# A change to a kernel

A Trainium2 kernel in raw Bass. Each change is traced through the code before it is run; then its result is given, and at the end why.

## The inputs

From the reference program:

~~~python
kernel_name = 'mk_early_fusion_d1_tok_img1024_r4_79979d'
~~~

The reference program's inputs, by name, type and shape:

~~~text
x: float32 [16, 3, 96, 96]
txt: float32 [16, 77, 256]
L0_tok_W: float32 [768, 256]
L0_tok_b: float32 [256]
L0_tok_cls_token: float32 [1, 1, 256]
L0_tok_pos_embedding: float32 [1, 37, 256]
L0_tok_gamma: float32 [256]
L0_tok_beta: float32 [256]
L0_attn_W_dq: float32 [128, 256]
L0_attn_W_uq: float32 [256, 128]
L0_attn_W_dkv: float32 [128, 256]
L0_attn_W_uk: float32 [256, 128]
L0_attn_W_uv: float32 [256, 128]
L0_attn_W_o: float32 [256, 256]
L0_ffn_w_gate: float32 [1024, 256]
L0_ffn_w_up: float32 [1024, 256]
L0_ffn_w_down: float32 [256, 1024]
~~~

## The kernel

This version passes the check below. Parts that the changes do not touch are left out, as marked.

~~~python
from contextlib import ExitStack
import concourse.bass as bass
# ... lines 3 to 8 stand in the diff
P = 128
BATCH = 16
PAIRS = BATCH // 2
PATCH = 16
SIDE = 6
NPATCH = SIDE * SIDE
IMG = NPATCH + 1
TXT = 77
T = IMG + TXT
E = 256
EK = E // P
PK = 3 * PATCH * PATCH // P
B_AT = 64
ROWS = B_AT + IMG
HEADS = 16
# ... lines 24 to 29 stand in the diff
EPS = 1e-5
TINY = 1e-5
QMAX = 127.0
# ... lines 33 to 39 stand in the diff
        def psum(name, shape):
            return ctx.enter_context(nc.psum_tensor(name, shape, F32))
        def sem(name):
            return ctx.enter_context(nc.semaphore(name))
# ... lines 44 to 51 stand in the diff
        bet = sb("bet", [P, E])
        dq_sb = sb("dq_sb", [P, E])
        uqT_sb = sb("uqT_sb", [P, E])
        dkvT_sb = sb("dkvT_sb", [P, EK, LAT])
# ... lines 56 to 65 stand in the diff
        wg = sb("wg", [P, EK, INNER], BF16)
        wu = sb("wu", [P, EK, INNER], BF16)
        wd = sb("wd", [P, IK, E], BF16)
# ... lines 69 to 72 left out
        w_inv = sb("w_inv", [P, 4])
        w_fac = sb("w_fac", [P, 4])
# ... lines 75 to 80 stand in the diff
        e_mv = sb("e_mv", [P, 2])
        e_ve = sb("e_ve", [P, 1])
        e_rs = sb("e_rs", [P, 1])
        a_st = sb("a_st", [P, 2, 6])
        a_mv = sb("a_mv", [P, 2, 2])
# ... lines 86 to 99 stand in the diff
        f_mv = sb("f_mv", [P, 2])
        f_ve = sb("f_ve", [P, 1])
        f_rs = sb("f_rs", [P, 1])
        fx = sb("fx", [P, E])
        fq = sb("fq", [P, E])
        fqb = sb("fqb", [P, E], BF16)
# ... lines 106 to 114 left out
        res = sb("res", [P, 2, E])
        S_ps = psum("S_ps", [P, GROUPS, 512])
        G_ps = psum("G_ps", [P, 512])
        U_ps = psum("U_ps", [P, 512])
        M0 = psum("M0", [P, 512])
        M1 = psum("M1", [P, 512])
# ... lines 121 to 127 stand in the diff
        ld_attn = sem("ld_attn")
        ld_ffn = sem("ld_ffn")
        ld_txt = sem("ld_txt")
        ld_pat = sem("ld_pat")
        stored = sem("stored")
        set_dve = sem("set_dve")
        set_pool = sem("set_pool")
# ... lines 135 to 140 stand in the diff
        wsum = sem("wsum")
# ... lines 142 to 147 stand in the diff
        s_emv = sem("s_emv")
# ... lines 149 to 155 left out
        s_ave = sem("s_ave")
# ... lines 157 to 177 stand in the diff
        s_h2 = sem("s_h2")
# ... lines 179 to 195 left out
        s_hT_ps = sem("s_hT_ps")
# ... lines 197 to 203 stand in the diff
        block = ctx.enter_context(nc.Block())
        @block.sync
        def _(sp):
            sp.dma_start(pat[:], patches[0]).then_inc(ld_pat, 16)
            sp.dma_start(w_emb[:], tok_w.rearrange("(k p) e -> p k e", p=P)).then_inc(ld_tok, 16)
            sp.dma_start(ident[:], identity).then_inc(ld_const, 16)
            sp.dma_start(dq_sb[:], w_dq).then_inc(ld_attn, 16)
            sp.dma_start(uqT_sb[:], w_uqT).then_inc(ld_attn, 16)
            sp.dma_start(dkvT_sb[:], w_dkvT.rearrange("(k p) e -> p k e", p=P)).then_inc(ld_attn, 16)
            sp.dma_start(uk_sb[:], w_uk.rearrange("(k p) e -> p k e", p=P)).then_inc(ld_attn, 16)
            sp.dma_start(uv_sb[:], w_uv.rearrange("(k p) e -> p k e", p=P)).then_inc(ld_attn, 16)
            sp.dma_start(oT_sb[:], w_oT.rearrange("(k p) e -> p k e", p=P)).then_inc(ld_attn, 16)
            sp.dma_start(wg_f[:].rearrange("p (k e) -> p k e", k=EK),
                         w_gateT.rearrange("(k p) e -> p k e", p=P)).then_inc(ld_ffn, 16)
            sp.dma_start(wu_f[:].rearrange("p (k e) -> p k e", k=EK),
                         w_upT.rearrange("(k p) e -> p k e", p=P)).then_inc(ld_ffn, 16)
# ... lines 220 to 226 stand in the diff
                sp.wait_ge(s_res, i * 2 + 1)
                sp.dma_start(out[bass.ds(i * 2, 1)].rearrange("o t e -> (o t) e"), res[0:T, 0])\
                    .then_inc(stored, 16)
                sp.wait_ge(s_res, i * 2 + 2)
                o = out[bass.ds(i * 2 + 1, 1)].rearrange("o t e -> (o t) e")
                sp.dma_start(o[IMG:IMG + B_AT], res[0:B_AT, 1]).then_inc(stored, 16)
                sp.dma_start(o[0:IMG], res[B_AT:ROWS, 1]).then_inc(stored, 16)
                sp.dma_start(o[ROWS:T], res[ROWS:T, 1]).then_inc(stored, 16)
            load_patches(1)
            load_patches(2)
            with sp.Fori(1, PAIRS - 2) as i:
                load_patches(i + 2)
                store(i - 1)
            for i in range(PAIRS - 2, PAIRS + 1):
                store(i - 1)
            sp.wait_ge(stored, PAIRS * 64)
        @block.gpsimd
        def _(pool):
            pool.memset(tokbias[:], 0.0).then_inc(zero_rows, 1)
# ... lines 246 to 255 stand in the diff
                pool.wait_ge(s_eve, i + 1)
                pool.tensor_tensor(e_rs[0:ROWS], e_ve[0:ROWS], nhalf[0:ROWS, 0:1], ALU.pow).then_inc(s_ers, 1)
            def ln1(i):
                pool.wait_ge(s_amv, i * 2 + 2)
                pool.tensor_tensor(a_ve[0:T], a_mv[0:T, :, 1], eps_t[0:T], ALU.add).then_inc(s_ave, 1)
                pool.wait_ge(s_ave, i + 1)
                pool.tensor_tensor(a_rs[0:T], a_ve[0:T], nhalf[0:T], ALU.pow).then_inc(s_ars, 1)
            def ln2(i, x):
                pool.wait_ge(s_fmv, i * 2 + x + 1)
                pool.tensor_tensor(f_ve[0:T], f_mv[0:T, 1:2], eps_t[0:T, 0:1], ALU.add).then_inc(s_fve, 1)
                pool.wait_ge(s_fve, i * 2 + x + 1)
# ... lines 267 to 277 stand in the diff
                iteration(i)
            ln2(PAIRS - 2, 0)
            ln2(PAIRS - 2, 1)
            ln2(PAIRS - 1, 0)
            ln2(PAIRS - 1, 1)
        @block.scalar
        def _(act):
# ... lines 285 to 290 stand in the diff
                act.dma_start(tokbias[at + 1:at + IMG],
                              tok_b.rearrange("(o e) -> o e", o=1).broadcast_to([NPATCH, E])).then_inc(ld_row, 16)
                act.dma_start(posrow[at:at + IMG], pos[0]).then_inc(ld_row, 16)
            act.dma_start(gam[:], gamma.rearrange("(o e) -> o e", o=1).broadcast_to([P, E])).then_inc(ld_tok, 16)
            act.dma_start(bet[:], beta.rearrange("(o e) -> o e", o=1).broadcast_to([P, E])).then_inc(ld_tok, 16)
            hp = h[:].rearrange("p (i x) e -> p i x e", x=2)
            tp = txt.rearrange("(i x) t e -> t i x e", x=2)
# ... lines 298 to 321 stand in the diff
                         M0[0:T].rearrange("p (x h d) -> p x h d", x=2, h=HEADS)).then_inc(s_v, 1)
            def exp(i, x):
# ... lines 324 to 330 stand in the diff
                for n in range(2):
                    c = (i * 2 + x) * 2 + n
                    act.wait_ge(s_gu_ps, c + 1)
                    act.activation(th[0:T, n], G_ps[0:T], ACT.Tanh, scale=xs[0:T, 2:3]).then_inc(s_th, 1)
            def evac_hT(i, x):
                act.wait_ge(s_hT_ps, i * 2 + x + 1)
                act.copy(hT[:].rearrange("p k t -> p (k t)"), fT_ps[:, 0:IK * T]).then_inc(s_hT, 1)
# ... lines 338 to 372 stand in the diff
                dve.wait_ge(s_emb_ps, i + 1)
                dve.tensor_tensor(emb[0:ROWS], emb_ps[0:ROWS], tokbias[0:ROWS], ALU.add).then_inc(s_emb, 1)
                dve.wait_ge(ld_txt, N_TXT)
                dve.wait_ge(s_emb, i + 1)
                dve.bn_stats(e_st[0:ROWS], emb[0:ROWS]).then_inc(s_est, 1)
                dve.wait_ge(ld_txt, N_TXT)
                dve.wait_ge(s_est, i + 1)
                dve.bn_aggr(e_mv[0:ROWS], e_st[0:ROWS]).then_inc(s_emv, 1)
            def embed_norm(i):
                dve.wait_ge(s_ers, i + 1)
                dve.tensor_scalar(embn[0:ROWS], emb[0:ROWS], e_mv[0:ROWS, 0:1], e_rs[0:ROWS, 0:1],
                                  ALU.subtract, ALU.mult).then_inc(s_embn, 1)
                dve.wait_ge(s_embn, i + 1)
                dve.tensor_tensor(emb[0:ROWS], embn[0:ROWS], gam[0:ROWS], ALU.mult).then_inc(s_embg, 1)
                dve.wait_ge(s_embg, i + 1)
                for x, at in ((0, 0), (1, B_AT)):
                    dve.tensor_tensor(hrow(i, x, at, at + IMG), emb[at:at + IMG], bet[at:at + IMG],
                                      ALU.add).then_inc(s_h[x], 1)
            def ln1_stats(i):
                for x in range(2):
                    dve.wait_ge(ld_txt, N_TXT)
                    dve.wait_ge(s_h[x], i + 1)
                    dve.bn_stats(a_st[0:T, x], hrow(i, x)).then_inc(s_ast[x], 1)
                for x in range(2):
                    dve.wait_ge(ld_txt, N_TXT)
                    dve.wait_ge(s_ast[x], i + 1)
                    dve.bn_aggr(a_mv[0:T, x], a_st[0:T, x]).then_inc(s_amv, 1)
            def ln1_norm(i):
                dve.wait_ge(s_ars, i + 1)
                if i is not 0:
                    dve.wait_ge(s_xnT_ps, i)
# ... lines 404 to 432 stand in the diff
                dve.wait_ge(s_rsum, i * 2 + x + 1)
                dve.tensor_tensor(y[0:T].rearrange("p (h d) -> p h d", h=HEADS), Y_ps[0:T, :, 0:HS],
                                  rsum[0:T].rearrange("p (h o) -> p h o", o=1).broadcast_to([T, HEADS, HS]),
                                  ALU.mult).then_inc(s_y, 1)
                dve.wait_ge(s_y, i * 2 + x + 1)
                dve.tensor_tensor(hrow(i, x), hrow(i, x), y[0:T], ALU.add).then_inc(s_h2, 1)
            def ln2_stats(i, x):
                n = i * 2 + x
                dve.wait_ge(ld_txt, N_TXT)
                dve.wait_ge(s_h2, n + 1)
                dve.bn_stats(f_st[0:T], hrow(i, x)).then_inc(s_fst, 1)
                dve.wait_ge(ld_txt, N_TXT)
                dve.wait_ge(s_fst, n + 1)
                dve.bn_aggr(f_mv[0:T], f_st[0:T]).then_inc(s_fmv, 1)
            def ffn_in(i, x):
                n = i * 2 + x
                dve.wait_ge(s_frs, n + 1)
                dve.tensor_scalar(fx[0:T], hrow(i, x), f_mv[0:T, 0:1], f_rs[0:T, 0:1],
                                  ALU.subtract, ALU.mult).then_inc(s_fx, 1)
# ... lines 452 to 457 left out
                dve.tensor_scalar(xs[0:T, 2:3], xs[0:T, 1:2], w_fac[0:T, 0:1], None, ALU.mult).then_inc(s_xs, 1)
                dve.tensor_scalar(xs[0:T, 3:4], xs[0:T, 1:2], xs[0:T, 1:2], w_fac[0:T, 1:2],
                                  ALU.mult, ALU.mult).then_inc(s_xs, 1)
                dve.wait_ge(s_xs, n * 6 + 3)
                dve.tensor_scalar(xs[0:T, 5:6], xs[0:T, 4:5], QMAX, None, ALU.mult).then_inc(s_xs, 1)
                dve.wait_ge(s_xs, n * 6 + 6)
                dve.tensor_scalar(fq[0:T], fx[0:T], xs[0:T, 5:6], MAGIC, ALU.mult, ALU.add).then_inc(s_fq, 1)
                dve.wait_ge(s_fq, n + 1)
                dve.tensor_scalar(fqb[0:T], fq[0:T], MAGIC, None, ALU.subtract).then_inc(s_fqb, 1)
# ... lines 467 to 469 left out
            def gate_up(i, x):
                for n in range(2):
                    c = (i * 2 + x) * 2 + n
                    dve.wait_ge(s_th, c + 1)
                    dve.scalar_tensor_tensor(ga[0:T, n], th[0:T, n], 1.0, G_ps[0:T], ALU.add, ALU.mult)\
                        .then_inc(s_ga, 1)
                    dve.wait_ge(s_ga, c + 1)
                    dve.tensor_tensor(hid[0:T, n * HALF:(n + 1) * HALF], ga[0:T, n], U_ps[0:T],
                                      ALU.mult).then_inc(s_hid, 1)
            def hidden_scale(i, x):
# ... lines 480 to 483 left out
                dve.tensor_scalar(hs[0:T, 1:2], hs[0:T, 0:1], xs[0:T, 3:4], TINY, ALU.mult, ALU.max).then_inc(s_hs, 1)
# ... lines 485 to 487 left out
                dve.tensor_scalar(hs[0:T, 4:5], hs[0:T, 2:3], xs[0:T, 3:4], QMAX, ALU.mult, ALU.mult).then_inc(s_hs, 1)
                dve.tensor_scalar(hs[0:T, 5:6], hs[0:T, 1:2], w_fac[0:T, 2:3], None, ALU.mult).then_inc(s_hs, 1)
            def hidden_int(i, x):
                n = i * 2 + x
                dve.wait_ge(s_hq, n + 1)
                dve.tensor_scalar(hqb[0:T], hq[0:T], MAGIC, None, ALU.subtract).then_inc(s_hqb, 1)
            def ffn_out(i, x):
# ... lines 495 to 497 left out
                if i is not 0:
                    dve.wait_ge(stored, i * 64)
# ... lines 500 to 511 stand in the diff
            dve.wait_ge(wsum, 1)
            dve.tensor_scalar(w_mean[:, 0:3], M0[:, 0:3], 1.0 / (E * INNER), TINY, ALU.mult, ALU.max).then_inc(wscale, 1)
            dve.wait_ge(wscale, 1)
            dve.reciprocal(w_inv[:, 0:3], w_mean[:, 0:3]).then_inc(wscale, 1)
            dve.tensor_scalar(w_fac[:, 0:1], w_mean[:, 0:1], 0.5 / QMAX, None, ALU.mult).then_inc(wscale, 1)
# ... lines 517 to 523 stand in the diff
                dve.tensor_scalar(w[:], w[:], w_inv[:, n:n + 1], MAGIC, ALU.mult, ALU.add).then_inc(wstep, 1)
                dve.wait_ge(wstep, 2 * n + 1)
                dve.tensor_scalar(flat, w[:], MAGIC, 1.0, ALU.subtract, ALU.min).then_inc(wstep, 1)
                dve.wait_ge(wstep, 2 * n + 2)
# ... lines 528 to 553 stand in the diff
                ffn_in(i - 1, 1)
                hidden_int(i - 1, 0)
                if not last:
                    embed_norm(i + 1)
                evac_fxT(i - 1, 1)
# ... lines 559 to 569 stand in the diff
                ffn_out(i - 1, 1)
                if not last:
                    ln1_norm(i + 1)
            with dve.Fori(1, PAIRS - 1) as i:
                iteration(i)
            iteration(PAIRS - 1, last=True)
            def ffn(i, x):
# ... lines 577 to 580 left out
                hidden_int(i, x)
                ffn_out(i, x)
            ffn(PAIRS - 1, 0)
            ln2_stats(PAIRS - 1, 1)
            ffn(PAIRS - 1, 1)
        @block.tensor
        def _(pe):
# ... lines 588 to 622 stand in the diff
                    pe.wait_ge(s_prob, (i * 2 + x) * 2)
# ... lines 624 to 677 stand in the diff
                pe.wait_ge(s_fqb, n + 1)
                if not (i is 0 and x == 0):
                    pe.wait_ge(s_hT, n)
                for k in range(EK):
                    mm = pe.transpose(fT_ps[:, k * T:(k + 1) * T], fqb[0:T, k * P:(k + 1) * P], ident_h[0:T, 0:T])
                mm.then_inc(s_fxT_ps, 1)
            def gate_up(i, x, n):
                c = (i * 2 + x) * 2 + n
                if n == 0:
                    pe.wait_ge(s_fxT, i * 2 + x + 1)
                    if not (i is 0 and x == 0):
# ... lines 689 to 691 left out
                for ps, w in ((G_ps, wg), (U_ps, wu)):
                    for k in range(EK):
                        mm = pe.matmul(ps[0:T], fxT[:, k], w[:, k, n * HALF:(n + 1) * HALF],
                                       start=k == 0, stop=k == EK - 1)
                mm.then_inc(s_gu_ps, 1)
            def transpose_hid(i, x):
                pe.wait_ge(s_hqb, i * 2 + x + 1)
                for k in range(IK):
                    mm = pe.transpose(fT_ps[:, k * T:(k + 1) * T], hqb[0:T, k * P:(k + 1) * P], ident_h[0:T, 0:T])
                mm.then_inc(s_hT_ps, 1)
            def down(i, x):
                pe.wait_ge(s_hT, i * 2 + x + 1)
                for k in range(IK):
                    mm = pe.matmul(D_ps[0:T], hT[:, k], wd[:, k], start=k == 0, stop=k == IK - 1)
                mm.then_inc(s_d_ps, 1)
            pe.wait_ge(ld_const, N_CONST)
            pe.wait_ge(ld_attn, N_ATTN)
            for o in range(EK):
                pe.matmul(M0[:, o * E:(o + 1) * E], dq_sb[:, o * P:(o + 1) * P], uqT_sb[:], start=True, stop=True)
# ... lines 711 to 729 stand in the diff
            pe.wait_ge(s_v, 1)
            pe.matmul(M0[:, 0:3], ones[:], w_abs[:, 0:3], start=True, stop=True).then_inc(wsum, 1)
# ... lines 732 to 761 stand in the diff
                values(i, 0)
# ... lines 763 to 775 stand in the diff
            iteration(PAIRS - 1, last=True)
            for x in range(2):
                transpose_fx(PAIRS - 1, x)
                gate_up(PAIRS - 1, x, 0)
                gate_up(PAIRS - 1, x, 1)
                transpose_hid(PAIRS - 1, x)
                down(PAIRS - 1, x)
def kernel(x, txt, L0_tok_W, L0_tok_b, L0_tok_cls_token, L0_tok_pos_embedding, L0_tok_gamma, L0_tok_beta,
# ... lines 784 to 786 left out
    import numpy as np
    import concourse.bacc as bacc
    from concourse.bass_utils import run_bass_kernel_spmd as run
    img = np.asarray(x).reshape(PAIRS, 2, 3, SIDE, PATCH, SIDE, PATCH).transpose(0, 1, 2, 4, 6, 3, 5)
    img = img.reshape(PAIRS, 2, PK, P, NPATCH).transpose(0, 3, 2, 1, 4)
    patches = np.zeros((PAIRS, P, PK, ROWS), img.dtype)
    patches[..., 1:IMG] = img[:, :, :, 0]
    patches[..., B_AT + 1:ROWS] = img[:, :, :, 1]
    order = np.arange(T)
    order_b = np.concatenate([order[IMG:IMG + B_AT], order[0:IMG], order[ROWS:T]])
    masks = np.zeros((P, P + 4 * T), ml_dtypes.bfloat16)
    masks[:, 0:P] = np.eye(P)
    for n, o in enumerate((order, order_b)):
        m = np.where(o[None, :] > o[:, None], NEG, 0.0)
# ... lines 801 to 818 stand in the diff
    args = {k: nc.dram_tensor(k, v.shape, mybir.dt.from_np(v.dtype), kind="ExternalInput").ap()
            for k, v in arrays.items()}
    out = nc.dram_tensor("out", (BATCH, T, E), F32, kind="ExternalOutput").ap()
# ... lines 822 to 824 left out
~~~

## The check

Each version is built for the chip and then run in the instruction-level simulator with its race detector on. The run must end, and the outputs must be finite and agree with the reference within bounds. A version can fail by a data race, a semaphore race, a deadlock, NaN or inf, wrong values, a read of memory that it has not written, or a refusal by the build. The simulator fills memory that was never written with NaN and refuses most reads of bytes that still belong to an earlier tile.

## Change 1, to the kernel above

~~~diff
--- before.py
+++ after.py
@@ -3,6 +3,7 @@
 from concourse import mybir
 F32 = mybir.dt.float32
 BF16 = mybir.dt.bfloat16
+F32R = mybir.dt.float32r
 ALU = mybir.AluOpType
 ACT = mybir.ActivationFunctionType
 AX_X = mybir.AxisListType.X
@@ -24,6 +25,8 @@
 HS = E // HEADS
 LAT = 128
 GROUPS = 4
+VC = 32
+PASSES = ((0, 0), (0, 1), (1, 0))
 INNER = 1024
 IK = INNER // P
 HALF = INNER // 2
@@ -33,7 +36,7 @@
 MAGIC = 1.5 * 2.0 ** 23
 NEG = -1e30
 def fusion_kernel(nc, patches, txt, tok_w, tok_b, cls, pos, gamma, beta, w_dq, w_uqT, w_dkvT, w_uk,
-                  w_uv, w_oT, w_gateT, w_upT, w_downT, identity, masks, head_cols, out):
+                  w_uv, w_oT, w_gateT, w_upT, w_downT, identity, masks, head_cols, ones_rows, out):
     with ExitStack() as ctx:
         def sb(name, shape, dt=F32):
             return ctx.enter_context(nc.sbuf_tensor(name, shape, dt))
@@ -44,8 +47,15 @@
         ident = sb("ident", [P, P])
         ident_h = sb("ident_h", [P, P], BF16)
         mask_sb = sb("mask_sb", [P, 4, T], BF16)
-        hcol = sb("hcol", [P, 8])
+        hcol = sb("hcol", [P, 2])
+        sel_f = sb("sel_f", [P, T])
+        sel = sb("sel", [P, T], F32R)
         w_emb = sb("w_emb", [P, PK, E])
+        w_emb_s = [sb(f"w_emb_{n}", [P, PK, E], F32R) for n in ("hi", "lo")]
+        dkvT_s = [sb(f"dkvT_{n}", [P, EK, LAT], F32R) for n in ("hi", "lo")]
+        wq_s = [sb(f"wq_{n}", [P, EK, E], F32R) for n in ("hi", "lo")]
+        k_eff_s = [sb(f"k_eff_{n}", [P, E], F32R) for n in ("hi", "lo")]
+        v_eff_s = [sb(f"v_eff_{n}", [P, E], F32R) for n in ("hi", "lo")]
         tokbias = sb("tokbias", [P, E])
         posrow = sb("posrow", [P, E])
         gam = sb("gam", [P, E])
@@ -56,10 +66,7 @@
         uk_sb = sb("uk_sb", [P, EK, LAT])
         uv_sb = sb("uv_sb", [P, EK, LAT])
         oT_sb = sb("oT_sb", [P, EK, E])
-        wq = sb("wq", [P, EK, E])
         wqT = sb("wqT", [P, EK, E])
-        k_eff = sb("k_eff", [P, E])
-        v_eff = sb("v_eff", [P, E])
         wg_f = sb("wg_f", [P, EK * INNER])
         wu_f = sb("wu_f", [P, EK * INNER])
         wd_f = sb("wd_f", [P, IK * E])
@@ -75,6 +82,7 @@
         nhalf = sb("nhalf", [P, 2])
         h = sb("h", [P, BATCH, E])
         pat = sb("pat", [P, PK, ROWS])
+        pat_s = [sb(f"pat_{n}", [P, PK, ROWS], F32R) for n in ("hi", "lo")]
         emb = sb("emb", [P, E])
         embn = sb("embn", [P, E])
         e_st = sb("e_st", [P, 6])
@@ -86,14 +94,16 @@
         a_ve = sb("a_ve", [P, 2])
         a_rs = sb("a_rs", [P, 2])
         xn = sb("xn", [P, 2, E])
-        xnT = sb("xnT", [P, EK, 2 * T])
-        ckvT = sb("ckvT", [P, 2 * T])
-        qT = sb("qT", [P, 2, EK, 2 * T])
-        kT = sb("kT", [P, 2, EK, 2 * T])
-        vone = sb("vone", [P, 2, HEADS, HS + 1])
-        nmax = sb("nmax", [P, EK, 2 * P])
-        qm = sb("qm", [P, 2, EK, T])
+        xnT_s = [sb(f"xnT_{n}", [P, EK, 2 * T], F32R) for n in ("hi", "lo")]
+        ckvT_s = [sb(f"ckvT_{n}", [P, 2 * T], F32R) for n in ("hi", "lo")]
+        qT_s = [sb(f"qT_{n}", [P, 2, EK, 2 * T], F32R) for n in ("hi", "lo")]
+        kT_s = [sb(f"kT_{n}", [P, EK, 2 * T], F32R) for n in ("hi", "lo")]
+        vone = sb("vone", [P, 2, HEADS, VC])
+        nmax = sb("nmax", [P, GROUPS, 4])
+        nmx = sb("nmx", [P, 4, P])
+        nmT = sb("nmT", [P, 4, T], F32R)
         prob = sb("prob", [P, GROUPS, 4, T])
+        yT = sb("yT", [P, 4, T])
         rsum = sb("rsum", [P, HEADS])
         y = sb("y", [P, E])
         f_st = sb("f_st", [P, 6])
@@ -121,7 +131,7 @@
         fT_ps = G_ps[:, :].bitcast(BF16)
         D_ps = U_ps[:, 0:E]
         emb_ps = M1[:, 0:E]
-        Y_ps = M0[:, 0:HEADS * (HS + 1)].rearrange("p (h d) -> p h d", h=HEADS)
+        Y_ps = M1[:].rearrange("p (h d) -> p h d", h=HEADS)
         ld_const = sem("ld_const")
         ld_tok = sem("ld_tok")
         ld_row = sem("ld_row")
@@ -135,6 +145,8 @@
         zero_rows = sem("zero_rows")
         wq_ps = sem("wq_ps")
         wq_sb = sem("wq_sb")
+        wt_split = sem("wt_split")
+        wt_lo = sem("wt_lo")
         keff_ps = sem("keff_ps")
         keff_sb = sem("keff_sb")
         wabs = sem("wabs")
@@ -142,6 +154,7 @@
         wscale = sem("wscale")
         wstep = sem("wstep")
         wternary = sem("wternary")
+        s_pat = [sem("s_pat_hi"), sem("s_pat_lo")]
         s_emb_ps = sem("s_emb_ps")
         s_emb = sem("s_emb")
         s_est = sem("s_est")
@@ -157,21 +170,24 @@
         s_ars = sem("s_ars")
         s_xn = sem("s_xn")
         s_xnT_ps = sem("s_xnT_ps")
-        s_xnT = sem("s_xnT")
+        s_xnT = [sem("s_xnT_hi"), sem("s_xnT_lo")]
         s_q_ps = sem("s_q_ps")
         s_ckv_ps = sem("s_ckv_ps")
-        s_ckv = sem("s_ckv")
-        s_q = sem("s_q")
+        s_ckv = [sem("s_ckv_hi"), sem("s_ckv_lo")]
+        s_q = [sem("s_q_hi"), sem("s_q_lo")]
         s_k_ps = sem("s_k_ps")
-        s_k = sem("s_k")
+        s_k = [sem("s_k_hi"), sem("s_k_lo")]
         s_v_ps = sem("s_v_ps")
         s_v = sem("s_v")
         s_s_ps = sem("s_s_ps")
         s_nmax = sem("s_nmax")
         s_nmT_ps = sem("s_nmT_ps")
-        s_qm = sem("s_qm")
+        s_nmx = sem("s_nmx")
+        s_nmT = sem("s_nmT")
         s_st_ps = sem("s_st_ps")
         s_prob = sem("s_prob")
+        s_yT_ps = sem("s_yT_ps")
+        s_yT = sem("s_yT")
         s_y_ps = sem("s_y_ps")
         s_rsum = sem("s_rsum")
         s_y = sem("s_y")
@@ -197,7 +213,7 @@
         s_hT = sem("s_hT")
         s_d_ps = sem("s_d_ps")
         s_res = sem("s_res")
-        N_CONST, N_TOK, N_ROW, N_ATTN, N_FFN, N_TXT = 64, 16, 96, 96, 48, 48
+        N_CONST, N_TOK, N_ROW, N_ATTN, N_FFN, N_TXT = 80, 48, 96, 96, 48, 48
         ZERO_ROWS = 2
         def hrow(i, x, a=0, b=T):
             return h[a:b, bass.ds(i * 2 + x, 1), :].rearrange("p o e -> p (o e)")
@@ -220,7 +236,8 @@
             sp.dma_start(wd_f[:].rearrange("p (k e) -> p k e", k=IK),
                          w_downT.rearrange("(k p) e -> p k e", p=P)).then_inc(ld_ffn, 16)
             def load_patches(i):
-                sp.wait_ge(s_emb_ps, i)
+                for part in s_pat:
+                    sp.wait_ge(part, i)
                 sp.dma_start(pat[:], patches[bass.ds(i, 1)].rearrange("o p k r -> (o p) k r"))\
                     .then_inc(ld_pat, 16)
             def store(i):
@@ -246,10 +263,15 @@
             pool.memset(posrow[:], 0.0).then_inc(zero_rows, 1)
             pool.memset(nhalf[:], -0.5).then_inc(set_pool, 1)
             pool.memset(ones[:], 1.0).then_inc(set_pool, 1)
-            pool.memset(nmax[:], 0.0).then_inc(set_pool, 1)
+            pool.memset(nmx[:], 0.0).then_inc(set_pool, 1)
             pool.memset(vone[:], 1.0).then_inc(set_pool, 1)
             pool.memset(eps_t[:], EPS).then_inc(set_pool, 1)
             pool.wait_ge(set_pool, 5)
+            def split_patches(i):
+                pool.wait_ge(s_pat[0], i + 1)
+                if i is not 0:
+                    pool.wait_ge(s_emb_ps, i)
+                pool.tensor_tensor(pat_s[1][:], pat[:], pat_s[0][:].bitcast(F32), ALU.subtract).then_inc(s_pat[1], 1)
             def embed(i):
                 pool.wait_ge(s_emv, i + 1)
                 pool.tensor_tensor(e_ve[0:ROWS], e_mv[0:ROWS, 1:2], eps_t[0:ROWS, 0:1], ALU.add).then_inc(s_eve, 1)
@@ -267,11 +289,14 @@
                 pool.tensor_tensor(f_rs[0:T], f_ve[0:T], nhalf[0:T, 0:1], ALU.pow).then_inc(s_frs, 1)
             def iteration(i):
                 ln2(i - 1, 0)
+                ln2(i - 1, 1)
+                split_patches(i + 1)
                 embed(i + 1)
-                ln2(i - 1, 1)
                 ln1(i + 1)
+            split_patches(0)
             embed(0)
             ln1(0)
+            split_patches(1)
             embed(1)
             ln1(1)
             with pool.Fori(1, PAIRS - 1) as i:
@@ -285,6 +310,7 @@
             act.dma_start(ident_h[:], masks[:, 0:P]).then_inc(ld_const, 16)
             act.dma_start(mask_sb[:], masks[:, P:P + 4 * T].rearrange("p (m t) -> p m t", m=4)).then_inc(ld_const, 16)
             act.dma_start(hcol[:], head_cols).then_inc(ld_const, 16)
+            act.dma_start(sel_f[:], ones_rows).then_inc(ld_const, 16)
             act.wait_ge(zero_rows, ZERO_ROWS)
             for at in (0, B_AT):
                 act.dma_start(tokbias[at:at + 1], cls[0]).then_inc(ld_row, 16)
@@ -298,24 +324,46 @@
             act.dma_start(hp[IMG:T, :, 0], tp[:, :, 0]).then_inc(ld_txt, 16)
             act.dma_start(hp[0:B_AT, :, 1], tp[0:B_AT, :, 1]).then_inc(ld_txt, 16)
             act.dma_start(hp[ROWS:T, :, 1], tp[B_AT:TXT, :, 1]).then_inc(ld_txt, 16)
+            def split_patches(i):
+                act.wait_ge(ld_pat, (i + 1) * 16)
+                if i is not 0:
+                    act.wait_ge(s_emb_ps, i)
+                act.copy(pat_s[0][:], pat[:]).then_inc(s_pat[0], 1)
+            split_patches(0)
+            act.wait_ge(ld_tok, N_TOK)
+            act.copy(w_emb_s[0][:], w_emb[:]).then_inc(wt_split, 1)
+            act.wait_ge(ld_const, N_CONST)
+            act.copy(sel[:], sel_f[:]).then_inc(wt_split, 1)
+            act.wait_ge(ld_attn, N_ATTN)
+            act.copy(dkvT_s[0][:], dkvT_sb[:]).then_inc(wt_split, 1)
             act.wait_ge(wq_ps, 1)
-            act.copy(wq[:].rearrange("p k e -> p (k e)"), M0[:]).then_inc(wq_sb, 1)
             act.copy(wqT[:].rearrange("p k e -> p (k e)"), M1[:]).then_inc(wq_sb, 1)
+            act.copy(wq_s[0][:].rearrange("p k e -> p (k e)"), M0[:]).then_inc(wt_split, 1)
             act.wait_ge(keff_ps, 1)
-            act.copy(k_eff[:], M0[:, 0:E]).then_inc(keff_sb, 1)
-            act.copy(v_eff[:], M0[:, E:2 * E]).then_inc(keff_sb, 1)
+            act.copy(k_eff_s[0][:], M1[:, 0:E]).then_inc(wt_split, 1)
+            act.copy(v_eff_s[0][:], M1[:, E:2 * E]).then_inc(wt_split, 1)
             def evac_xnT(i):
                 act.wait_ge(s_xnT_ps, i + 1)
-                act.copy(xnT[:].rearrange("p k t -> p (k t)"), M0[:, 0:EK * 2 * T]).then_inc(s_xnT, 1)
-            def evac_ckv_q(i):
+                act.copy(xnT_s[0][:].rearrange("p k t -> p (k t)"), M0[:, 0:EK * 2 * T]).then_inc(s_xnT[0], 1)
+            def evac_ckv(i):
                 act.wait_ge(s_ckv_ps, i + 1)
-                act.copy(ckvT[:], M0[:, 0:2 * T]).then_inc(s_ckv, 1)
+                act.copy(ckvT_s[0][:], M0[:, 0:2 * T]).then_inc(s_ckv[0], 1)
+            def evac_q(i):
                 act.wait_ge(s_q_ps, i + 1)
                 if i is not 0:
                     act.wait_ge(s_st_ps, (i * 2) * 2)
                 for odd in range(2):
-                    act.activation(qT[:, odd].rearrange("p k t -> p (k t)"), M1[:, 0:EK * 2 * T], ACT.Copy,
-                                   scale=hcol[:, odd:odd + 1]).then_inc(s_q, 1)
+                    act.activation(qT_s[0][:, odd].rearrange("p k t -> p (k t)"), M1[:, 0:EK * 2 * T], ACT.Copy,
+                                   scale=hcol[:, odd:odd + 1]).then_inc(s_q[0], 1)
+            def evac_k(i):
+                act.wait_ge(s_k_ps, i + 1)
+                act.copy(kT_s[0][:].rearrange("p k t -> p (k t)"), M1[:, 0:EK * 2 * T]).then_inc(s_k[0], 1)
+            def evac_max(i, x):
+                act.wait_ge(s_nmT_ps, i * 2 + x + 1)
+                act.copy(nmT[:].rearrange("p c t -> p (c t)"), M1[:, 0:4 * T]).then_inc(s_nmT, 1)
+            def evac_yT(i, x):
+                act.wait_ge(s_yT_ps, i * 2 + x + 1)
+                act.copy(yT[:].rearrange("p c t -> p (c t)"), M0[:, 0:4 * T]).then_inc(s_yT, 1)
             def evac_v(i):
                 act.wait_ge(s_v_ps, i + 1)
                 act.copy(vone[0:T, :, :, 0:HS],
@@ -324,7 +372,7 @@
                 for n in range(2):
                     act.wait_ge(s_st_ps, (i * 2 + x) * 2 + n + 1)
                     if not (i is 0 and x == 0):
-                        act.wait_ge(s_y_ps, i * 2 + x)
+                        act.wait_ge(s_yT_ps, i * 2 + x)
                     act.activation(prob[0:T, 2 * n:2 * n + 2].rearrange("p g c t -> p g (c t)"),
                                    S_ps[0:T, 2 * n:2 * n + 2, 0:4 * T], ACT.Exp).then_inc(s_prob, 1)
             def tanh(i, x):
@@ -338,35 +386,53 @@
             def quant(i, x):
                 act.wait_ge(s_hs, (i * 2 + x) * 5 + 4)
                 act.activation(hq[0:T], hid[0:T], ACT.Copy, scale=hs[0:T, 4:5], bias=MAGIC).then_inc(s_hq, 1)
-            def attn_front(i):
-                evac_xnT(i)
-                evac_ckv_q(i)
-                evac_v(i)
-            attn_front(0)
+            evac_xnT(0)
+            evac_ckv(0)
+            evac_q(0)
+            evac_k(0)
+            evac_v(0)
+            evac_max(0, 0)
             exp(0, 0)
+            split_patches(1)
+            evac_yT(0, 0)
+            evac_max(0, 1)
             exp(0, 1)
+            evac_yT(0, 1)
             def ffn(i, x):
                 tanh(i, x)
                 quant(i, x)
                 evac_hT(i, x)
-            def iteration(i):
+            def iteration(i, last=False):
                 evac_xnT(i)
-                evac_ckv_q(i)
+                evac_ckv(i)
+                evac_q(i)
                 tanh(i - 1, 0)
+                evac_k(i)
                 evac_v(i)
+                if not last:
+                    split_patches(i + 1)
+                evac_max(i, 0)
                 exp(i, 0)
                 quant(i - 1, 0)
                 evac_hT(i - 1, 0)
+                evac_yT(i, 0)
+                evac_max(i, 1)
                 tanh(i - 1, 1)
                 exp(i, 1)
                 quant(i - 1, 1)
                 evac_hT(i - 1, 1)
-            with act.Fori(1, PAIRS) as i:
+                evac_yT(i, 1)
+            with act.Fori(1, PAIRS - 1) as i:
                 iteration(i)
+            iteration(PAIRS - 1, last=True)
             ffn(PAIRS - 1, 0)
             ffn(PAIRS - 1, 1)
         @block.vector
         def _(dve):
+            def low(n, lo, whole, hi):
+                dve.wait_ge(wt_split, n)
+                dve.tensor_tensor(lo, whole, hi.bitcast(F32), ALU.subtract).then_inc(wt_lo, 1)
+            low(1, w_emb_s[1][:], w_emb[:], w_emb_s[0][:])
             dve.wait_ge(ld_row, N_ROW)
             dve.tensor_tensor(tokbias[0:ROWS], tokbias[0:ROWS], posrow[0:ROWS], ALU.add).then_inc(set_dve, 1)
             def embed_stats(i):
@@ -404,29 +470,41 @@
                 for x in range(2):
                     dve.tensor_scalar(xn[0:T, x], hrow(i, x), a_mv[0:T, x, 0:1], a_rs[0:T, x:x + 1],
                                       ALU.subtract, ALU.mult).then_inc(s_xn, 1)
-            def evac_k(i):
-                dve.wait_ge(s_k_ps, i + 1)
+            def low_xnT(i):
+                dve.wait_ge(s_xnT[0], i + 1)
+                dve.tensor_tensor(xnT_s[1][:].rearrange("p k t -> p (k t)"), M0[:, 0:EK * 2 * T],
+                                  xnT_s[0][:].bitcast(F32).rearrange("p k t -> p (k t)"),
+                                  ALU.subtract).then_inc(s_xnT[1], 1)
+            def low_ckv(i):
+                dve.wait_ge(s_ckv[0], i + 1)
+                dve.tensor_tensor(ckvT_s[1][:], M0[:, 0:2 * T], ckvT_s[0][:].bitcast(F32),
+                                  ALU.subtract).then_inc(s_ckv[1], 1)
+            def low_q(i):
                 for odd in range(2):
-                    dve.tensor_scalar(kT[:, odd].rearrange("p k t -> p (k t)"), M1[:, 0:EK * 2 * T],
-                                      hcol[:, 2 + odd:3 + odd], hcol[:, 4 + odd:5 + odd],
-                                      ALU.mult, ALU.add).then_inc(s_k, 1)
+                    dve.wait_ge(s_q[0], i * 2 + 2)
+                    dve.scalar_tensor_tensor(qT_s[1][:, odd].rearrange("p k t -> p (k t)"), M1[:, 0:EK * 2 * T],
+                                             hcol[:, odd:odd + 1],
+                                             qT_s[0][:, odd].bitcast(F32).rearrange("p k t -> p (k t)"),
+                                             ALU.mult, ALU.subtract).then_inc(s_q[1], 1)
+            def low_k(i):
+                dve.wait_ge(s_k[0], i + 1)
+                dve.tensor_tensor(kT_s[1][:].rearrange("p k t -> p (k t)"), M1[:, 0:EK * 2 * T],
+                                  kT_s[0][:].bitcast(F32).rearrange("p k t -> p (k t)"),
+                                  ALU.subtract).then_inc(s_k[1], 1)
             def row_max(i, x):
+                n = i * 2 + x
                 for j in range(GROUPS):
-                    dve.wait_ge(s_s_ps, (i * 2 + x) * 4 + j + 1)
-                    if j == 0 and not (i is 0 and x == 0):
-                        dve.wait_ge(s_nmT_ps, i * 2 + x)
-                    c = 32 * j + HS
-                    dve.tensor_reduce(nmax[0:T, :, c:c + P - HS + 1:P - HS],
-                                      S_ps[0:T, j, 0:4 * T].rearrange("p (b o k) -> p b o k", b=2, o=2),
+                    dve.wait_ge(s_s_ps, n * 4 + j + 1)
+                    dve.tensor_reduce(nmax[0:T, j], S_ps[0:T, j, 0:4 * T].rearrange("p (c k) -> p c k", c=4),
                                       AX_X, ALU.max, negate=True).then_inc(s_nmax, 1)
-            def add_max(i, x):
-                dve.wait_ge(s_nmT_ps, i * 2 + x + 1)
                 if not (i is 0 and x == 0):
-                    dve.wait_ge(s_st_ps, (i * 2 + x) * 2)
-                for odd in range(2):
-                    dve.tensor_tensor(qm[:, odd],
-                                      M1[:, 0:4 * T].rearrange("p (b o t) -> p b o t", b=2, o=2)[:, :, odd],
-                                      qT[:, odd, :, x * T:(x + 1) * T], ALU.add).then_inc(s_qm, 1)
+                    dve.wait_ge(s_nmT_ps, n)
+                dve.wait_ge(s_nmax, n * 4 + 4)
+                hi = nmx[0:T, :, 0:P - 31:32].rearrange("p c j -> p j c")
+                lo = nmx[0:T, :, 1:P - 30:32].rearrange("p c j -> p j c")
+                dve.tensor_copy(hi.bitcast(F32R), nmax[0:T]).then_inc(s_nmx, 1)
+                dve.wait_ge(s_nmx, n * 2 + 1)
+                dve.tensor_tensor(lo, nmax[0:T], hi, ALU.subtract).then_inc(s_nmx, 1)
             def attn_out(i, x):
                 dve.wait_ge(s_y_ps, i * 2 + x + 1)
                 dve.reciprocal(rsum[0:T], Y_ps[0:T, :, HS]).then_inc(s_rsum, 1)
@@ -500,12 +578,20 @@
                 dve.scalar_tensor_tensor(res[0:T, x], D_ps[0:T], hs[0:T, 5:6], hrow(i, x),
                                          ALU.mult, ALU.add).then_inc(s_res, 1)
             dve.wait_ge(set_dve, 1)
-            dve.wait_ge(ld_tok, 3 * 16)
+            dve.wait_ge(ld_tok, N_TOK)
+            low(3, dkvT_s[1][:], dkvT_sb[:], dkvT_s[0][:])
+            low(4, wq_s[1][:].rearrange("p k e -> p (k e)"), M0[:], wq_s[0][:].rearrange("p k e -> p (k e)"))
+            low(6, k_eff_s[1][:], M1[:, 0:E], k_eff_s[0][:])
+            low(6, v_eff_s[1][:], M1[:, E:2 * E], v_eff_s[0][:])
             embed_stats(0)
             embed_norm(0)
             dve.wait_ge(ld_txt, N_TXT)
             ln1_stats(0)
             ln1_norm(0)
+            low_xnT(0)
+            low_ckv(0)
+            low_q(0)
+            low_k(0)
             dve.wait_ge(ld_ffn, N_FFN)
             for n, w in enumerate((wg_f, wu_f, wd_f)):
                 dve.tensor_reduce(w_abs[:, n:n + 1], w[:], AX_X, ALU.add, apply_absolute_value=True).then_inc(wabs, 1)
@@ -517,7 +603,6 @@
             dve.tensor_scalar(w_fac[:, 1:2], w_mean[:, 0:1], w_mean[:, 1:2], 0.5 / QMAX / QMAX,
                               ALU.mult, ALU.mult).then_inc(wscale, 1)
             dve.tensor_scalar(w_fac[:, 2:3], w_mean[:, 2:3], 1.0 / QMAX, None, ALU.mult).then_inc(wscale, 1)
-            evac_k(0)
             def ternary(n, w, wt):
                 flat = wt[:].rearrange("p k e -> p (k e)")
                 dve.wait_ge(wscale, 5)
@@ -528,26 +613,26 @@
                 dve.tensor_scalar(flat, flat, -1.0, None, ALU.max).then_inc(wternary, 1)
             ternary(0, wg_f, wg)
             row_max(0, 0)
-            add_max(0, 0)
             embed_stats(1)
             ternary(1, wu_f, wu)
             embed_norm(1)
             row_max(0, 1)
             attn_out(0, 0)
-            add_max(0, 1)
             ternary(2, wd_f, wd)
             attn_out(0, 1)
             ln2_stats(0, 0)
             ln1_stats(1)
             ln1_norm(1)
             def iteration(i, last=False):
+                low_xnT(i)
                 ffn_in(i - 1, 0)
                 evac_fxT(i - 1, 0)
+                low_ckv(i)
+                low_q(i)
                 ln2_stats(i - 1, 1)
                 gate_up(i - 1, 0)
-                evac_k(i)
+                low_k(i)
                 row_max(i, 0)
-                add_max(i, 0)
                 if not last:
                     embed_stats(i + 1)
                 hidden_scale(i - 1, 0)
@@ -559,11 +644,10 @@
                 ffn_out(i - 1, 0)
                 row_max(i, 1)
                 attn_out(i, 0)
-                add_max(i, 1)
                 gate_up(i - 1, 1)
                 hidden_scale(i - 1, 1)
+                hidden_int(i - 1, 1)
                 attn_out(i, 1)
-                hidden_int(i - 1, 1)
                 ln2_stats(i, 0)
                 if not last:
                     ln1_stats(i + 1)
@@ -588,35 +672,44 @@
             def transpose_xn(i):
                 pe.wait_ge(s_xn, i * 2 + 2)
                 if i is not 0:
-                    pe.wait_ge(s_y, i * 2)
+                    pe.wait_ge(s_yT, i * 2)
                 for x in range(2):
                     for k in range(EK):
                         mm = pe.transpose(M0[:, (k * 2 + x) * T:(k * 2 + x + 1) * T],
                                           xn[0:T, x, k * P:(k + 1) * P], ident[0:T, 0:T])
                 mm.then_inc(s_xnT_ps, 1)
-            def project_ckv_q(i):
-                pe.wait_ge(s_xnT, i + 1)
+            def project_ckv(i):
+                for part in s_xnT:
+                    pe.wait_ge(part, i + 1)
                 for k in range(EK):
-                    mm = pe.matmul(M0[:, 0:2 * T], dkvT_sb[:, k], xnT[:, k], start=k == 0, stop=k == EK - 1)
+                    for n, (a, b) in enumerate(PASSES):
+                        mm = pe.matmul(M0[:, 0:2 * T], dkvT_s[a][:, k], xnT_s[b][:, k],
+                                       start=k == 0 and n == 0, stop=k == EK - 1 and n == 2)
                 mm.then_inc(s_ckv_ps, 1)
+            def project_q(i):
                 if i is not 0:
-                    pe.wait_ge(s_qm, i * 4)
+                    pe.wait_ge(s_y, i * 2)
                 for o in range(EK):
                     for k in range(EK):
-                        mm = pe.matmul(M1[:, o * 2 * T:(o + 1) * 2 * T], wq[:, k, o * P:(o + 1) * P], xnT[:, k],
-                                       start=k == 0, stop=k == EK - 1)
+                        for n, (a, b) in enumerate(PASSES):
+                            mm = pe.matmul(M1[:, o * 2 * T:(o + 1) * 2 * T], wq_s[a][:, k, o * P:(o + 1) * P],
+                                           xnT_s[b][:, k], start=k == 0 and n == 0, stop=k == EK - 1 and n == 2)
                 mm.then_inc(s_q_ps, 1)
             def project_v(i):
-                pe.wait_ge(s_ckv, i + 1)
+                for part in s_ckv:
+                    pe.wait_ge(part, i + 1)
                 for x in range(2):
-                    mm = pe.matmul(M0[0:T, x * E:(x + 1) * E], ckvT[:, x * T:(x + 1) * T], v_eff[:],
-                                   start=True, stop=True)
+                    for n, (a, b) in enumerate(PASSES):
+                        mm = pe.matmul(M0[0:T, x * E:(x + 1) * E], ckvT_s[a][:, x * T:(x + 1) * T], v_eff_s[b][:],
+                                       start=n == 0, stop=n == 2)
                 mm.then_inc(s_v_ps, 1)
             def project_k(i):
-                pe.wait_ge(s_q, i * 2 + 2)
+                for part in s_q:
+                    pe.wait_ge(part, i * 2 + 2)
                 for o in range(EK):
-                    mm = pe.matmul(M1[:, o * 2 * T:(o + 1) * 2 * T], k_eff[:, o * P:(o + 1) * P], ckvT[:],
-                                   start=True, stop=True)
+                    for n, (a, b) in enumerate(PASSES):
+                        mm = pe.matmul(M1[:, o * 2 * T:(o + 1) * 2 * T], k_eff_s[a][:, o * P:(o + 1) * P], ckvT_s[b][:],
+                                       start=n == 0, stop=n == 2)
                 mm.then_inc(s_k_ps, 1)
             def scores(i, x):
                 if not (i is 0 and x == 0):
@@ -624,54 +717,63 @@
                 for j in range(GROUPS):
                     pe.matmul(S_ps[0:T, j, 0:4 * T], ident_h[0:T, 0:T],
                               mask_sb[0:T, 2 * x:2 * x + 1].broadcast_to([T, 4, T]), start=True, stop=False)
-                pe.wait_ge(s_k, i * 2 + 2)
-                for b in range(EK):
-                    for odd in range(2):
-                        c = b * 2 + odd
+                for part in s_k:
+                    pe.wait_ge(part, i + 1)
+                for c in range(4):
+                    for n, (a, b) in enumerate(PASSES):
                         for j in range(GROUPS):
                             mm = pe.matmul(S_ps[0:T, j, c * T:(c + 1) * T],
-                                           qT[32 * j:32 * j + 32, odd, b, x * T:(x + 1) * T],
-                                           kT[32 * j:32 * j + 32, odd, b, x * T:(x + 1) * T],
-                                           start=False, stop=c == 3)
-                            if c == 3:
+                                           qT_s[a][32 * j:32 * j + 32, c % 2, c // 2, x * T:(x + 1) * T],
+                                           kT_s[b][32 * j:32 * j + 32, c // 2, x * T:(x + 1) * T],
+                                           start=False, stop=c == 3 and n == 2)
+                            if c == 3 and n == 2:
                                 mm.then_inc(s_s_ps, 1)
             def transpose_max(i, x):
-                pe.wait_ge(s_nmax, (i * 2 + x) * 4 + 4)
-                if i is 0 and x == 0:
-                    pe.wait_ge(s_k, 2)
+                pe.wait_ge(s_nmx, (i * 2 + x) * 2 + 2)
                 for c in range(4):
-                    mm = pe.transpose(M1[:, c * T:(c + 1) * T], nmax[0:T, c // 2, (c % 2) * P:(c % 2 + 1) * P],
-                                      ident[0:T, 0:T])
+                    mm = pe.transpose(M1[:, c * T:(c + 1) * T], nmx[0:T, c], ident[0:T, 0:T])
                 mm.then_inc(s_nmT_ps, 1)
             def scores_T(i, x):
                 for j in range(GROUPS):
                     pe.matmul(S_ps[0:T, j, 0:4 * T], ident_h[0:T, 0:T],
                               mask_sb[0:T, 2 * x + 1:2 * x + 2].broadcast_to([T, 4, T]), start=True, stop=False)
-                pe.wait_ge(s_qm, (i * 2 + x) * 2 + 2)
-                for b in range(EK):
-                    for odd in range(2):
-                        c = b * 2 + odd
+                for c in range(4):
+                    for n, (a, b) in enumerate(PASSES):
                         for j in range(GROUPS):
-                            mm = pe.matmul(S_ps[0:T, j, c * T:(c + 1) * T],
-                                           kT[32 * j:32 * j + 32, odd, b, x * T:(x + 1) * T],
-                                           qm[32 * j:32 * j + 32, odd, b, :],
-                                           start=False, stop=c == 3)
-                            if c == 3 and j % 2:
-                                mm.then_inc(s_st_ps, 1)
+                            pe.matmul(S_ps[0:T, j, c * T:(c + 1) * T],
+                                      kT_s[a][32 * j:32 * j + 32, c // 2, x * T:(x + 1) * T],
+                                      qT_s[b][32 * j:32 * j + 32, c % 2, c // 2, x * T:(x + 1) * T],
+                                      start=False, stop=False)
+                pe.wait_ge(s_nmT, i * 2 + x + 1)
+                for j in range(GROUPS):
+                    mm = pe.matmul(S_ps[0:T, j, 0:4 * T], sel[32 * j:32 * j + 32],
+                                   nmT[32 * j:32 * j + 32].rearrange("p c t -> p (c t)"), start=False, stop=True)
+                    if j % 2:
+                        mm.then_inc(s_st_ps, 1)
             def values(i, x):
                 pe.wait_ge(s_prob, (i * 2 + x) * 2 + 2)
                 pe.wait_ge(s_v, i + 1)
                 if x == 1:
-                    pe.wait_ge(s_y, i * 2 + 1)
-                for hd in range(HEADS):
-                    b, j, odd = hd // 8, hd % 8 // 2, hd % 2
-                    mm = pe.matmul(Y_ps[0:T, hd], prob[0:T, j, b * 2 + odd], vone[0:T, x, hd],
-                                   start=True, stop=True)
+                    pe.wait_ge(s_yT, i * 2 + 1)
+                for g in range(4):
+                    for n in range(4):
+                        hd = 4 * g + n
+                        b, j, odd = hd // 8, hd % 8 // 2, hd % 2
+                        mm = pe.matmul(M0[VC * n:VC * n + VC, g * T:(g + 1) * T], vone[0:T, x, hd],
+                                       prob[0:T, j, b * 2 + odd], start=True, stop=True)
+                mm.then_inc(s_yT_ps, 1)
+            def transpose_y(i, x):
+                pe.wait_ge(s_yT, i * 2 + x + 1)
+                for g in range(4):
+                    mm = pe.transpose(M1[0:T, g * P:(g + 1) * P], yT[:, g], ident[:])
                 mm.then_inc(s_y_ps, 1)
             def embed(i):
-                pe.wait_ge(ld_pat, (i + 1) * 16)
+                for part in s_pat:
+                    pe.wait_ge(part, i + 1)
                 for k in range(PK):
-                    mm = pe.matmul(emb_ps[0:ROWS], pat[:, k], w_emb[:, k], start=k == 0, stop=k == PK - 1)
+                    for n, (a, b) in enumerate(PASSES):
+                        mm = pe.matmul(emb_ps[0:ROWS], pat_s[a][:, k], w_emb_s[b][:, k],
+                                       start=k == 0 and n == 0, stop=k == PK - 1 and n == 2)
                 mm.then_inc(s_emb_ps, 1)
             def transpose_fx(i, x):
                 n = i * 2 + x
@@ -711,19 +813,19 @@
             for o in range(EK):
                 mm = pe.matmul(M1[:, o * E:(o + 1) * E], uqT_sb[:, o * P:(o + 1) * P], dq_sb[:], start=True, stop=True)
             mm.then_inc(wq_ps, 1)
-            pe.wait_ge(wq_sb, 2)
+            pe.wait_ge(wq_sb, 1)
             for k in range(EK):
-                pe.matmul(M0[:, 0:E], uk_sb[:, k], wqT[:, k], start=k == 0, stop=k == EK - 1)
+                pe.matmul(M1[:, 0:E], uk_sb[:, k], wqT[:, k], start=k == 0, stop=k == EK - 1)
             for k in range(EK):
-                mm = pe.matmul(M0[:, E:2 * E], uv_sb[:, k], oT_sb[:, k], start=k == 0, stop=k == EK - 1)
+                mm = pe.matmul(M1[:, E:2 * E], uv_sb[:, k], oT_sb[:, k], start=k == 0, stop=k == EK - 1)
             mm.then_inc(keff_ps, 1)
-            pe.wait_ge(ld_tok, 3 * 16)
+            pe.wait_ge(wt_lo, 5)
             embed(0)
-            pe.wait_ge(keff_sb, 2)
             pe.wait_ge(set_pool, 5)
             transpose_xn(0)
             pe.wait_ge(s_emb, 1)
-            project_ckv_q(0)
+            project_ckv(0)
+            project_q(0)
             project_v(0)
             project_k(0)
             pe.wait_ge(wabs, 3)
@@ -732,30 +834,34 @@
             scores(0, 0)
             transpose_max(0, 0)
             scores_T(0, 0)
-            pe.wait_ge(s_qm, 2)
+            pe.wait_ge(s_nmT, 1)
             embed(1)
             pe.wait_ge(wscale, 1)
             values(0, 0)
             scores(0, 1)
             pe.wait_ge(s_emb, 2)
+            transpose_y(0, 0)
+            pe.wait_ge(s_y, 1)
             transpose_max(0, 1)
             scores_T(0, 1)
             values(0, 1)
+            pe.wait_ge(s_nmT, 2)
+            transpose_y(0, 1)
             pe.wait_ge(wternary, 3)
             def iteration(i, last=False):
+                transpose_xn(i)
                 transpose_fx(i - 1, 0)
-                transpose_xn(i)
-                project_ckv_q(i)
+                project_ckv(i)
+                project_q(i)
                 gate_up(i - 1, 0, 0)
                 project_v(i)
                 project_k(i)
                 gate_up(i - 1, 0, 1)
                 scores(i, 0)
-                pe.wait_ge(s_k, i * 2 + 2)
                 transpose_max(i, 0)
                 scores_T(i, 0)
                 if not last:
-                    pe.wait_ge(s_qm, i * 4 + 2)
+                    pe.wait_ge(s_nmT, i * 2 + 1)
                     embed(i + 1)
                 transpose_hid(i - 1, 0)
                 down(i - 1, 0)
@@ -763,13 +869,19 @@
                 transpose_fx(i - 1, 1)
                 scores(i, 1)
                 gate_up(i - 1, 1, 0)
-                if not last:
+                if last:
+                    pe.wait_ge(s_nmT, i * 2 + 1)
+                else:
                     pe.wait_ge(s_emb, i + 2)
+                transpose_y(i, 0)
+                pe.wait_ge(s_y, i * 2 + 1)
                 transpose_max(i, 1)
                 scores_T(i, 1)
                 gate_up(i - 1, 1, 1)
                 values(i, 1)
                 transpose_hid(i - 1, 1)
+                pe.wait_ge(s_nmT, i * 2 + 2)
+                transpose_y(i, 1)
                 down(i - 1, 1)
             with pe.Fori(1, PAIRS - 1) as i:
                 iteration(i)
@@ -801,18 +913,18 @@
         masks[0:T, P + 2 * n * T:P + (2 * n + 1) * T] = m
         masks[0:T, P + (2 * n + 1) * T:P + (2 * n + 2) * T] = m.T
     row = np.arange(P)
-    head_cols = np.zeros((P, 8), np.float32)
+    head_cols = np.zeros((P, 2), np.float32)
     for odd in range(2):
         own = row // HS % 2 == odd
         head_cols[:, odd] = own * HS ** -0.5
-        head_cols[:, 2 + odd] = own
-        head_cols[:, 4 + odd] = row % 32 == (HS if odd == 0 else 0)
+    ones_rows = np.repeat((row % 32 < 2).astype(np.float32)[:, None], T, 1)
     arrays = {
         "patches": patches, "txt": txt, "tok_w": L0_tok_W, "tok_b": L0_tok_b, "cls": L0_tok_cls_token,
         "pos": L0_tok_pos_embedding, "gamma": L0_tok_gamma, "beta": L0_tok_beta, "w_dq": L0_attn_W_dq,
         "w_uqT": L0_attn_W_uq.T, "w_dkvT": L0_attn_W_dkv.T, "w_uk": L0_attn_W_uk, "w_uv": L0_attn_W_uv,
         "w_oT": L0_attn_W_o.T, "w_gateT": L0_ffn_w_gate.T, "w_upT": L0_ffn_w_up.T, "w_downT": L0_ffn_w_down.T,
         "identity": np.eye(P, dtype=np.float32), "masks": masks, "head_cols": head_cols,
+        "ones_rows": ones_rows,
     }
     arrays = {k: np.ascontiguousarray(v) for k, v in arrays.items()}
     nc = bacc.Bacc("TRN2", target_bir_lowering=False, num_devices=1)
~~~

### Trace

1. The hunks in diff order.
 - F32R, VC=32 and PASSES are added, with a `ones_rows` argument.
 - SBUF gains hi/lo F32R pairs for w_emb, dkvT, wq, k_eff, v_eff, pat, xnT, ckvT, qT and kT, plus sel, nmx, nmT and yT. wq, k_eff, v_eff and qm go.
 - Y_ps moves from M0 to M1.
 - New semaphores are wt_split, wt_lo, s_pat, s_nmx, s_nmT and s_yT; several others become pairs. N_CONST becomes 80 and N_TOK 48.
 - Sync: load_patches waits on s_pat.
 - Pool: split_patches, and a new order.
 - ACT: hi copies, evac_k, evac_max and evac_yT; the last trip is peeled.
 - DVE: the low_* functions, row_max through nmx, and hidden_int moved ahead of attn_out.
 - PE: three-pass products, the sel matmul, values into M0, transpose_y into M1, and a new order.
 - Host: head_cols shrinks and ones_rows is added.

2. Space and constants. The largest additions per partition are w_emb_s 12,288 B, pat_s 4,848 B and qT 3,648 B net; growth is about 30 KB. The printed large tensors (h 16,384, three float weights of 8,192 each) leave the total far below 208 KiB. PSUM stays at S_ps with 4 banks plus G, U, M0 and M1, eight in all. N_CONST: ident, ident_h, mask, hcol, sel_f = 5×16 = 80. N_TOK: w_emb, gam, bet = 48. Both agree.

3. Setup. Do the M1 keff products overwrite wqT too early? PE waits `wq_sb` 1, which follows the M1 copy, while ACT and then DVE still read M0, another bank. ACT's wt_split order is w_emb 1, sel 2, dkvT 3, wq 4, k_eff 5, v_eff 6; DVE's low calls wait 1, 3, 4, 6, 6. They give wt_lo = 5, and PE waits `wt_lo` 5 before embed(0) writes M1 and transpose_xn(0) writes M0. All these reads are therefore over, and sel is written too.

4. Patches. Split 0: ACT waits ld_pat 16, then Pool waits s_pat[0] 1. Load 1 waits both at 1, so pat is free. Split 1 waits `s_emb_ps` 1 on both engines, so pat_s is free. Middle trip, i=3: ACT splits patch 4, needing ld_pat 80; sync issued load 4 in trip 2 after s_pat reached 4, which split 3 gave in iteration 2. Last: ACT, Pool and PE all run i=1..6 in the loop, splitting up to 7, and sync loads up to 7. Counts agree.

5. Projection and banks. transpose_xn(i) writes M0 after `s_yT` 2i, so evac_yT is done. ACT reads M0 first; DVE's low_xnT waits s_xnT[0], so the two never collide on the bank. project_ckv waits both parts. project_q writes M1 after `s_y` 2i, when attn_out(i-1,1) has read it; at i=0 the s_emb 1 wait covers emb_ps. project_v waits both s_ckv; project_k waits both s_q at 2i+2. scores wait both s_k at i+1, so M1 is free for transpose_max. Are the SBUF halves overwritten early? Every evac waits for a PE increment that comes after the old readers in program order, and the Trainium skill says MATMULs complete in program order.

6. Row maximum. `0:P-31:32` picks 0, 32, 64, 96 and `1:P-30:32` picks 1, 33, 65, 97: four each, matching nmax [T,4,4]. The other columns hold the Pool memset of zero. nmx is rewritten after s_nmT_ps ≥ n; the copy follows s_nmax 4n+4, and the low part follows s_nmx 2n+1. PE waits 2n+2, then transposes into M1. After evac_max, sel, whose rows have row%32<2, sums hi and lo over 32 rows: minus the maximum for group j, column (c,t). Correct. scores_T's start=True mask write to S_ps follows row_max through s_nmx. Row tile j writes only bank j, so the row-tile collision named by the Trainium skill does not arise.

7. Values. Output is [32,114] at partition 32n, columns g*114: 456 of 512. Each is a complete one-matmul group, so clearing the bits of quadrant n loses no partial sum. The K=114 matmuls differ in column tile, which may share a bank. yT is fully written, since n covers 128 partitions. transpose_y places head 4g+n at column 128g+32n, which is Y_ps's head with stride 32; column 16 is the sum from the ones. evac_v rewrites only 0:HS, so the ones stay.

8. M1 rotation, i=3: transpose_max(3,0); evac_max gives s_nmT 7; PE waits 7, then embed(4); PE waits s_emb 5, then transpose_y(3,0); PE waits s_y 7, then transpose_max(3,1); later PE waits s_nmT 8, then transpose_y(3,1). Each write follows the previous reader. At i=7 the `last` branch waits s_nmT 15 in place of s_emb.

9. Can the new orders deadlock? ACT in trip i blocks in evac_yT(i,0) on values(i,0), which needs only exp(i,0), s_v and earlier PE work. PE's transpose_hid(i-1,0) needs quant(i-1,0), which precedes evac_yT. DVE does row_max(i,1) and then attn_out(i,0); PE does scores(i,1), transpose_y(i,0) and then transpose_max(i,1): consistent. ACT's evac_max(i,1) precedes tanh(i-1,1), whose second half needs gate_up after scores_T(i,1), which needs only that evac_max. At the end PE wants hidden_int(i-1,1) before transpose_y(i,1); DVE now does hidden_int first. Pool's ln2(i-1,1) needs DVE's ln2_stats, which comes before embed_stats(i+1). No cycle appears.

10. Moved code. Pool's ln2(i-1,1) overwrites f_rs, which ffn_in(i-1,0) reads; it waits s_fmv from stats issued after that read on DVE. The earlier hidden_int(i-1,1) overwrites hqb after quant, which ACT runs after evac_hT(i-1,0), so its transpose has finished.

11. Legality. Each DVE difference has one PSUM input; Pool's split touches SBUF only. F32R operands are written as F32R by their producers; nmx's high part is written as F32R but transposed as F32. F32R moving widths are 228, 256, 114 and 456. The stationary width 101 of pat_s is odd; the Trainium skill does not say that this is refused. hi·hi + hi·lo + lo·hi drops only the lo·lo term, so accuracy stays near fp32.

12. Weighing. No fault on any schedule was found. The riskiest access is M1, shared by embedding, maxima and Y; `pe.wait_ge(s_y, i * 2 + 1)` before transpose_max closes its tightest reuse. What remains is an unseen builder rule on F32R shapes. The forecast is a pass.

Verdict before the run: it passes the check (chance of passing: 79 in 100).

### Result

The version passed the check.

## Why change 1 passed

A near version deadlocked:

~~~text
DeadlockException: Deadlock detected!
simulate(): machine quiescent with 27 timeline(s) still parked — deadlock:
  core 0 I-1994: parked on SemWait { wait: SyncWait { sync_type: semaphore, id: 183, ant_name: Some("s_hqb"), wait_mode: sem_ge_reg, wait_value: None, wait_reg: Some("PE_tmp_1825") }, receive_overhead_ns: 29 }
  core 0 I-203: parked on SemWait { wait: SyncWait { sync_type: semaphore, id: 136, ant_name: Some("s_amv"), wait_mode: sem_ge_reg, wait_value: None, wait_reg: Some("Pool_tmp_200") }, receive_overhead_ns: 35 }
[cut]
~~~

From that version to this one:

~~~diff
--- before.py
+++ after.py
@@ -647,6 +647,6 @@
                 gate_up(i - 1, 1)
                 hidden_scale(i - 1, 1)
+                hidden_int(i - 1, 1)
                 attn_out(i, 1)
-                hidden_int(i - 1, 1)
                 ln2_stats(i, 0)
                 if not last:
~~~

The likeliest break was the end of an iteration, where the queues must agree. PE now runs `transpose_hid(i - 1, 1)` before `transpose_y(i, 1)`, and `s_y_ps` is incremented by `transpose_y`, no longer by the value products. On DVE, `attn_out(i, 1)` waits for that `s_y_ps`; `hidden_int(i - 1, 1)` gives the `s_hqb` that `transpose_hid` needs. So `hidden_int(i - 1, 1)` must precede `attn_out(i, 1)`, and in this version it does. Its own input, `s_hq`, comes from ACT's `quant(i - 1, 1)`, which needs nothing from `transpose_y(i, 1)`.

The near version had the two DVE calls the other way round: PE parked on `s_hqb`, DVE on `s_y_ps`, each holding what the other needed. The message shows I-1994 waiting on `s_hqb` with a PE register. I-203 waits on `s_amv` with a Pool register, which is Pool's `ln1`; its producer `ln1_stats(i + 1)` stands later on the stuck DVE queue. DVE's own parked wait is in the cut part, so `s_y_ps` is read from the code. The rule comes from the code: waits in one queue block everything after them.

On a chip. No chip run of this version is shown, and a pass in the simulator leaves that open.

The trace in hindsight. The forecast was right. Step 9 decided it: "DVE now does hidden_int first". Step 1's lists of what is new are incomplete: the tensor `sel_f` and the semaphore `s_yT_ps` are new as well. Step 2 is false in "growth is about 30 KB": the printed additions less the removals come to 34,360 B; the conclusion on space is not affected. Step 11 is false in "Each DVE difference has one PSUM input": the low parts of `w_emb`, `dkvT` and `nmx` have none, all inputs being in SBUF; the limit of one still holds. The result settles step 11's doubt about the odd stationary width 101 as far as the build is concerned. Step 12 named the reuse of M1 as the riskiest place; the near version broke in the queue order of step 9 instead.

To carry over. When a change moves the increment that one engine awaits behind another instruction on its producer's queue, as `s_y_ps` moved behind `transpose_hid`, list the waits of both queues in order and check that neither blocks before giving what the other needs first.
